# A change to a kernel

A Trainium2 kernel in raw Bass. Each change is traced through the code before it is run; then its result is given, and at the end why.

## The inputs

The reference program's inputs, by name, type and shape:

~~~text
L0_attn_x: float32 [16, 256, 128]
L0_attn_w_qkv: float32 [384, 128]
L0_attn_b_qkv: float32 [384]
L0_attn_w_proj: float32 [128, 128]
L0_attn_b_proj: float32 [128]
L0_attn_pos_independent: float32 [32, 2]
L0_ffn_Wqkv: float32 [6, 128, 3072]
L0_ffn_q_scale: float32 [6, 64]
L0_ffn_k_scale: float32 [6, 64]
L0_ffn_Wo: float32 [6, 1024, 128]
L0_ffn_ln_g: float32 [6, 128]
L0_ffn_ln_b: float32 [6, 128]
L0_ffn_W1: float32 [6, 128, 682]
L0_ffn_b1: float32 [6, 682]
L0_ffn_W2: float32 [6, 341, 128]
L0_ffn_b2: float32 [6, 128]
~~~

## The kernel

This version passes the check below. Parts that the changes do not touch are left out, as marked.

~~~python
from contextlib import ExitStack
import concourse.bass as bass
import numpy as np
from concourse import mybir
F32 = mybir.dt.float32
BF16 = mybir.dt.bfloat16
F32R = mybir.dt.float32r
ALU = mybir.AluOpType
ACT = mybir.ActivationFunctionType
AX = mybir.AxisListType.X
P = 128
B, T, D = 16, 256, 128
TQ = T // P
H = 16
# ... lines 15 to 18 left out
HD = 64
HPC = P // HD
NCH = H // HPC
L = 6
WIN = 32
FI = 341
FC = 3
KB = P + WIN
SPAN = P + KB
S0W = 3 * P
# ... lines 29 to 32 left out
ORDER = [16 * a + r if r < 16 else HD // 2 + 16 * a + r - 16 for a in range(2) for r in range(32)]
C_ID, C_CAUSAL, C_LOCAL, C_COS, C_SIN, C_BLK, C_CEN, C_ONE, C_POS = 0, 128, 512, 800, 1312, 1824, 1952, 2080, 2081
C_N = C_POS + 2 * P
A_Q, A_K, A_V, A_P, A_N = 0, 512, 1024, 1152, 1280
V_BQ, V_BK, V_BV, V_BP, V_POS, V_N = 0, 4, 8, 9, 10, 11
WCH = 2 * P
W_V = NCH * WCH
# ... lines 40 to 46 stand in the diff
F_1 = F_O + NCH * P
F_G = F_1 + 2 * FC * P
F_B = F_G + 1
F_B1 = F_B + 1
F_2 = F_B1 + 2 * FC
F_B2 = F_2 + FC * P
WF_N = F_B2 + 1
def sequence_kernel(nc, x, consts, toeplitz, hope_w, hope_v, attn_w, ffn_w, out):
    with ExitStack() as ctx:
        def sb(name, shape, dt=F32):
            return ctx.enter_context(nc.sbuf_tensor(name, shape, dt))
        def sem(name):
            return ctx.enter_context(nc.semaphore(name))
        stream = sb("stream", [P, B * T])
# ... lines 61 to 64 left out
        wf = sb("wf", [P, WF_N])
        identb = sb("identb", [P, P], BF16)
        causalb = sb("causalb", [P, S0W], BF16)
        localb = sb("localb", [P, SPAN], BF16)
        mean_w = sb("mean_w", [P, P])
        eps = sb("eps", [P, 1])
        dev = sb("dev", [P, T])
        dsq = sb("dsq", [P, T])
        logv = sb("logv", [P, T])
        rstd = sb("rstd", [P, T])
        xn = sb("xn", [P, T])
        first = ExitStack()
        def sb0(name, shape, dt=F32):
            return first.enter_context(nc.sbuf_tensor(name, shape, dt))
# ... lines 79 to 82 left out
        hw = sb0("hw", [P, A_N])
        hbias = sb0("hbias", [P, 8])
        qh = sb0("qh", [P, NC0, T])
        kh = sb0("kh", [P, NC0, T])
# ... lines 87 to 89 left out
        pt0 = sb0("pt0", [P, 2, S0W])
# ... lines 91 to 94 left out
        wh = sb("wh", [P, W_V], F32R)
        wr = sb("wr", [P, W_V], F32R)
        wvh = sb("wvh", [P, NCH * P], F32R)
        wvr = sb("wvr", [P, NCH * P], F32R)
        xh = sb("xh", [P, 2, T], F32R)
        xr = sb("xr", [P, 2, T], F32R)
        cosw = sb("cosw", [P, 2 * T])
        sinw = sb("sinw", [P, 2 * T])
        sq = sb("sq", [P, 2 * T])
# ... lines 104 to 106 left out
        qkr = sb("qkr", [P, 2, 2 * T])
        kr = sb("kr", [P, 2, T])
        lg = sb("lg", [P, T + 4])
        rq = sb("rq", [P, 2, 4])
        nb = sb("nb", [P, 2, 4])
        psum = sb("psum", [P, 2, 4])
        rec = sb("rec", [P, 2, 4])
        pp = sb("pp", [P, 2, HPC, SPAN])
# ... lines 115 to 120 stand in the diff
        b1g = sb("b1g", [P, 2 * FC])
        nh = sb("nh", [P, T], F32R)
        nr = sb("nr", [P, T], F32R)
        xm = sb("xm", [P, T])
        xs2 = sb("xs2", [P, T])
        fval = sb("fval", [P, FC, T])
        fgate = sb("fgate", [P, FC, T])
        fact = sb("fact", [P, FC, T])
# ... lines 129 to 135 stand in the diff
        blk = cst[:, C_BLK:C_BLK + P]
        cen = cst[:, C_CEN:C_CEN + P]
        pos_done = sem("pos_done")
        mean_done = sem("mean_done")
# ... lines 140 to 148 left out
        qk_done = sem("qk_done")
        v_done = sem("v_done")
        s_done = sem("s_done")
        n_done = sem("n_done")
        t_done = sem("t_done")
        pv_done = sem("pv_done")
        y_done = sem("y_done")
        cen_done = sem("cen_done")
        fvar_done = sem("fvar_done")
        b1_done = sem("b1_done")
        w1_done = sem("w1_done")
        w2_done = sem("w2_done")
# ... lines 161 to 168 left out
        pt0_ready = sem("pt0_ready")
# ... lines 170 to 174 left out
        v_ready = sem("v_ready")
        qkc_ready = sem("qkc_ready")
        qkx_ready = sem("qkx_ready")
        kr_ready = sem("kr_ready")
# ... lines 179 to 183 left out
        xm_ready = sem("xm_ready")
        xs2_ready = sem("xs2_ready")
# ... lines 186 to 189 left out
        xnew_ready = sem("xnew_ready")
# ... lines 191 to 200 left out
        sq_ready = sem("sq_ready")
        log2_ready = sem("log2_ready")
        rn_ready = sem("rn_ready")
        p_ready = sem("p_ready")
        pt_ready = sem("pt_ready")
        aot_ready = sem("aot_ready")
        fdsq_ready = sem("fdsq_ready")
        flog_ready = sem("flog_ready")
        frstd_ready = sem("frstd_ready")
        nh_ready = sem("nh_ready")
# ... lines 211 to 216 stand in the diff
        vlow_ready = sem("vlow_ready")
        xr_ready = sem("xr_ready")
        qks_ready = sem("qks_ready")
        qkr_ready = sem("qkr_ready")
        sc_ready = sem("sc_ready")
        nr_ready = sem("nr_ready")
        w1r_ready = sem("w1r_ready")
        fh_ready = sem("fh_ready")
# ... lines 225 to 231 left out
        wo_in = sem("wo_in")
# ... lines 233 to 235 left out
        FIRST = 1
        block = ctx.enter_context(nc.Block())
        def slot(t, n):
            return t[:, bass.ds(n * T, T)]
# ... lines 240 to 248 left out
        def present(p, lag, k0, k1):
            return k0 if p >= lag else k1
        def pipeline(eng, step):
            def sequence(l, s, par, k1, k2, role=None, more=True):
                if role == "first":
                    at = (0, B - 1, B - 2, 1)
                elif role == "second":
                    at = (1, 0, B - 1, 2)
                elif role == "last":
                    at = (B - 1, B - 2, B - 3, 0 if more else None)
                else:
                    at = (s, s - 1, s - 2, s + 1)
# ... lines 261 to 281 left out
        def _(sp):
# ... lines 283 to 287 left out
            sp.dma_start(hv[:, :], hope_v).then_inc(hope_in, 16)
            sp.dma_start(hw[:, :], hope_w).then_inc(hope_in, 16)
            sp.dma_start(cst[:, :], consts).then_inc(consts_in, 16)
            sp.dma_start(toep[:, :], toeplitz).then_inc(toep_in, 16)
            for g in range(1, 4):
                load_x(g).then_inc(x_in, 16)
            sp.dma_start(wa[:, :], attn_w[0]).then_inc(wa_in, 16)
            sp.dma_start(wf[:, F_O:F_1], ffn_w[0, :, F_O:F_1]).then_inc(wo_in, 16)
            sp.dma_start(wf[:, F_1:F_2], ffn_w[0, :, F_1:F_2]).then_inc(w1_in, 16)
            sp.dma_start(wf[:, F_2:WF_N], ffn_w[0, :, F_2:WF_N]).then_inc(w2_in, 16)
            for l in range(1, L):
                sp.wait_ge(low_ready, l * NCH + FIRST)
                sp.wait_ge(vlow_ready, l * 2 + FIRST)
# ... lines 301 to 307 stand in the diff
                sp.wait_ge(b1_ready, l + FIRST)
                sp.dma_start(wf[:, F_1:F_2], ffn_w[l, :, F_1:F_2]).then_inc(w1_in, 16)
                sp.wait_ge(w2_done, l * B + FIRST)
                sp.wait_ge(xnew_ready, l * B + FIRST)
                sp.dma_start(wf[:, F_2:WF_N], ffn_w[l, :, F_2:WF_N]).then_inc(w2_in, 16)
            for g in range(4):
                sp.wait_ge(total_ready, g + 1 + FIRST)
                sp.dma_start(out[g * 4:(g + 1) * 4].rearrange("b p t -> p b t"),
                             skip[:, g * 4 * T:(g + 1) * 4 * T].rearrange("p (b t) -> p b t", t=T)).then_inc(out_in, 16)
            sp.wait_ge(out_in, 64)
        @block.tensor
        def _(pe):
            mm = nc.tensor.matmul
            for own in (pos_done, mean_done, var_done, q0_done, k0_done, v0_done, s0_done, t0_done, pv0_done,
                        aot0_done, y0_done, qk_done, v_done, s_done, n_done, pv_done, t_done, y_done,
                        cen_done, fvar_done, b1_done, w1_done, w2_done):
                pe.sem_inc(own, FIRST)
            def mean(src, e):
                pe.wait_ge(log_ready, e + FIRST)
                mm(FF[:, 0:T], mean_w[:, :], src, start=True, stop=True).then_inc(mean_done, 1)
            def variance(e):
                pe.wait_ge(dsq_ready, e + 1 + FIRST)
                mm(FF[:, 0:T], mean_w[:, :], dsq[:, :], start=True, stop=True).then_inc(var_done, 1)
            def q_project(b, r):
# ... lines 332 to 345 stand in the diff
                pe.wait_ge(setup_ready, 1 + FIRST)
                pe.wait_ge(x0_in, 16)
                mean(slot(stream, 0), 0)
                variance(0)
                pe.wait_ge(hope_in, 32)
                pe.wait_ge(consts_in, 16)
                for c in range(2):
                    last = mm(OO[:, c:c + 1], cst[0:64, C_POS + c * P:C_POS + (c + 1) * P],
# ... lines 354 to 359 left out
            def body(b, prev, nxt):
                def scores0(h):
                    c, s = h // HPC0, STRIP * (h % HPC0)
                    sc = (S0, S1)[h % 2]
# ... lines 364 to 380 left out
                for h in range(H):
# ... lines 382 to 402 left out
                    if prev and h == SLOT_MEAN2:
                        pe.wait_ge(x1_ready, b + FIRST)
                        mean(slot(skip, b - 1), 2 * b)
                    if prev and h == SLOT_VAR2:
                        variance(2 * b)
                    if nxt and h == SLOT_MEAN1:
                        if not prev:
                            pe.wait_ge(x_in, 48)
                        mean(slot(stream, b + 1), 2 * b + 1)
                    if nxt and h == SLOT_VAR1:
                        variance(2 * b + 1)
                    if nxt and h == SLOT_Q0:
                        pe.wait_ge(ln_ready, 2 * b + 2 + FIRST)
                        q_project(b + 1, 0)
# ... lines 417 to 423 stand in the diff
                for i in range(3):
                    last = nc.tensor.transpose(tb[:, i * P:(i + 1) * P], prob0[:, h % 2, i * P:(i + 1) * P], ident)
                last.then_inc(t0_done, 1)
            def values0(b, h):
# ... lines 428 to 430 left out
                pe.wait_ge(pt0_ready, b * H + h + 1 + FIRST)
                o = OO[:, 0:TQ * H * (HD0 + 1)].rearrange("p (t h e) -> p t h e", t=TQ, h=H)
                hh = h % H
                mm(o[:, 0, hh, :], pt0[:, h % 2, 0:P], v0[:, 0, hh, :], start=True, stop=True)
                mm(o[:, 1, hh, :], pt0[:, h % 2, P:2 * P], v0[:, 0, hh, :], start=True, stop=False)
                mm(o[:, 1, hh, :], pt0[:, h % 2, 2 * P:3 * P], v0[:, 1, hh, :], start=False, stop=True)\
# ... lines 437 to 442 left out
            def project(b, e):
                pe.wait_ge(log_ready, e + FIRST)
                pe.wait_ge(aot0_ready, b + 1 + FIRST)
                mm(FF[:, 0:T], hw[:, A_P:A_P + P], aot0[:, :], start=True, stop=True).then_inc(y0_done, 1)
            def finish():
                transposes0(B, -1, True)
                values0(B, -2)
                values0(B, -1)
                output(B - 1)
                project(B - 1, 2 * B - 1)
                pe.wait_ge(x1_ready, B + FIRST)
                mean(slot(skip, B - 1), 2 * B - 1)
                variance(2 * B - 1)
# ... lines 456 to 492 stand in the diff
                    pe.wait_ge(kr_ready, G - 1 + FIRST)
                    for sc in (S0, S1):
                        mm(sc[:, 0:SPAN], identb[:, :], localb[:, :], start=True, stop=False)
                    for i, sc in enumerate((S0, S1)):
                        f = HD * i
                        mm(sc[:, 0:P], qkr[f:f + HD, par, 0:P], kr[f:f + HD, par, 0:P], start=False, stop=False)
                    for i, sc in enumerate((S0, S1)):
                        f = HD * i
# ... lines 501 to 506 stand in the diff
                    if role == "first":
                        pe.wait_ge(vlow_ready, l * 2 + h + 1 + FIRST)
                    if present(p, 4, k0, k1):
                        pe.wait_ge(pt_ready, G - 3 + FIRST)
                    pe.wait_ge(v_ready, 4 * n + g + FIRST)
                    ts, ws = slice(t * P, (t + 1) * P), slice(h * VH, (h + 1) * VH)
# ... lines 513 to 518 stand in the diff
                    pe.wait_ge(ptp_ready, G - 3 + FIRST)
                    pe.wait_ge(aot_ready, G - 4 + FIRST)
                    if p == 4:
                        pe.wait_ge(v_ready, 4 * n + 2 + FIRST)
                    if p == 0:
                        pe.wait_ge(v_ready, 4 * n + FIRST)
                    for i in range(HPC):
                        mm(OO[i * HD:(i + 1) * HD, 0:KB], vs[:, 0, c, i, :], pt[:, par, i, 0, :],
                           start=True, stop=False, skip_group_check=True)
                    for i in range(HPC):
# ... lines 529 to 551 stand in the diff
                    for c in range(2 * FC):
                        last = mm(NV[:, B1_AT + c:B1_AT + c + 1], wf[:, F_1 + c * P:F_1 + (c + 1) * P],
                                  wf[:, F_B:F_B + 1], start=True, stop=True)
                    last.then_inc(b1_done, 1)
                if k0:
                    pe.wait_ge(sq_ready, G + 1 + FIRST)
                    pe.wait_ge(rq_ready, G + FIRST)
                    mm(NV[:, 0:T], blk, sq[:, T:2 * T], start=True, stop=True)
                    for t in range(TQ):
                        last = mm(NV[:, T + 2 * t:T + 2 * t + 2], sq[:, t * P:(t + 1) * P], cst[:, C_BLK:C_BLK + P:HD],
                                  start=True, stop=True)
                    last.then_inc(n_done, 1)
                if role == "second" and p == 7:
                    pe.wait_ge(w1r_ready, l + 1 + FIRST)
                    pe.wait_ge(w2_in, l * 16 + 16)
            def up(m, j):
                pe.wait_ge(nr_ready, m + 1 + FIRST)
                if j:
                    pe.wait_ge(fval_ready, m * FC + j + FIRST)
                for i in range(2):
                    c = (2 * j + i) * P
                    o = FF[:, i * T:(i + 1) * T]
                    mm(o, w1r[:, c:c + P], nh[:, :], start=True, stop=False)
                    mm(o, w1h[:, c:c + P], nr[:, :], start=False, stop=False)
                    last = mm(o, w1h[:, c:c + P], nh[:, :], start=False, stop=True)
                last.then_inc(w1_done, 1)
            pipeline(pe, step)
        @block.vector
        def _(dve):
# ... lines 581 to 586 left out
            def centre(src, e):
                dve.wait_ge(mean_done, e + 1 + FIRST)
                dve.wait_ge(ln_ready, e + FIRST)
                v.tensor_tensor(dev[:, :], src, FF[:, 0:T], ALU.subtract).then_inc(dev_ready, 1)
# ... lines 591 to 596 left out
            v.memset(xs2[:, :], 0.0).then_inc(setup_ready, 1)
            dve.wait_ge(setup_ready, 1 + FIRST)
            centre(slot(stream, 0), 0)
            scale(xn[:, :], 0)
            dve.wait_ge(consts_in, 16)
            v.tensor_copy(identb[:, :], ident).then_inc(casts_ready, 1)
            v.tensor_copy(causalb[:, :], cst[:, C_CAUSAL:C_CAUSAL + S0W]).then_inc(casts_ready, 1)
            v.tensor_copy(localb[:, :], cst[:, C_LOCAL:C_LOCAL + SPAN]).then_inc(casts_ready, 1)
            v.tensor_copy(identr[:, :], ident).then_inc(casts_ready, 1)
            dve.wait_ge(hope_in, 32)
            v.tensor_scalar(hbias[:, 0:4], hv[:, V_BQ:V_BQ + 4], HD0 ** -0.5, cst[:, C_ONE:C_ONE + 1],
                            ALU.mult, ALU.add)
            v.tensor_copy(hbias[:, 4:6], hv[:, V_BK:V_BK + 2])
            dve.wait_ge(pos_done, 1 + FIRST)
            v.tensor_tensor(hbias[:, 6:8], OO[:, 0:2], hv[:, V_BK + 2:V_BK + 4], ALU.add).then_inc(hbias_ready, 1)
            dve.wait_ge(hbias_ready, 1 + FIRST)
            def k_evac(b, r):
# ... lines 614 to 620 stand in the diff
            def body(b, prev, nxt):
                for h in range(H):
                    sc = (S0, S1)[h % 2]
                    dve.wait_ge(s0_done, b * H + h + 1 + FIRST)
                    v.tensor_reduce(nmax0[:, h, 0:1], sc[:, 0:P], AX, ALU.max, negate=True)
                    v.tensor_reduce(nmax0[:, h, 1:2], sc[:, P:S0W], AX, ALU.max, negate=True)\
# ... lines 627 to 629 left out
                    if h == SLOT_Q1:
# ... lines 631 to 633 left out
                        v.tensor_copy(v0[:, :, :, 0:HD0], NV[:, 0:T].rearrange("p (t h e) -> p t h e", t=TQ, h=H))\
# ... lines 635 to 639 left out
                    if prev and h == SLOT_MEAN2:
                        centre(slot(skip, b - 1), 2 * b)
                    if prev and h == SLOT_VAR2 + 1:
                        scale(slot(stream, b - 1), 2 * b)
                    if nxt and h == SLOT_MEAN1:
                        centre(slot(stream, b + 1), 2 * b + 1)
                    if nxt and h == SLOT_VAR1 + 1:
                        scale(xn[:, :], 2 * b + 1)
                    if nxt and h == SLOT_K0:
                        k_evac(b + 1, 0)
            def pt_evac(b, h, prev):
# ... lines 651 to 657 stand in the diff
                o = OO[:, 0:TQ * H * (HD0 + 1)].rearrange("p (k e) -> p k e", e=HD0 + 1)
                v.reciprocal(rec0[:, :], o[:, :, HD0]).then_inc(rec0_ready, 1)
                dve.wait_ge(rec0_ready, b + 1 + FIRST)
                v.tensor_tensor(ao0[:, :, :].rearrange("p t (h e) -> p (t h) e", e=HD0), o[:, :, 0:HD0],
                                rec0[:, :].unsqueeze(2).to_broadcast([P, TQ * H, HD0]), ALU.mult)\
                    .then_inc(ao0_ready, 1)
            def add_x(b):
                dve.wait_ge(y0_done, b + 1 + FIRST)
                v.scalar_tensor_tensor(slot(skip, b), FF[:, 0:T], hv[:, V_BP:V_BP + 1], slot(stream, b),
                                       ALU.add, ALU.add).then_inc(x1_ready, 1)
            def finish():
                pt_evac(B, -1, True)
                normalise(B - 1)
                add_x(B - 1)
                centre(slot(skip, B - 1), 2 * B - 1)
                scale(slot(stream, B - 1), 2 * B - 1)
            attention0(dve, prepare, body, finish)
            def step(l, n, at, p, k0, k1, k2, role, odd):
                G = n * NCH + p
                if role == "first" and p == 0:
# ... lines 678 to 681 left out
                    last.then_inc(tables_ready, 1)
                    dve.wait_ge(tables_ready, l + 1 + FIRST)
                if present(p, 3, k0, k1):
                    dve.wait_ge(p_ready, G - 2 + FIRST)
# ... lines 686 to 696 stand in the diff
                    par = (p - 1) % 2
                    dve.wait_ge(rn_ready, G + FIRST)
                    dve.wait_ge(qkr_ready, G + FIRST)
                    if present(p, 3, k0, k1):
                        dve.wait_ge(s_done, G - 2 + FIRST)
                        dve.wait_ge(p_ready, G - 2 + FIRST)
                    v.scalar_tensor_tensor(kr[:, par, :], NV[:, 0:T], NORM_MAX, qkr[:, par, T:2 * T],
                                           ALU.min, ALU.mult).then_inc(kr_ready, 1)
                    v.tensor_scalar(rq[:, par, :], NV[:, T:T + 4], NORM_MAX, None, ALU.min).then_inc(rq_ready, 1)
                if role == "second" and p == 7:
                    dve.wait_ge(b1_done, l + 1 + FIRST)
                    v.tensor_tensor(b1g[:, :], NV[:, B1_AT:B1_AT + 2 * FC], wf[:, F_B1:F_B1 + 2 * FC], ALU.add)\
                        .then_inc(b1_ready, 1)
                if present(p, 4, k0, k1):
                    dve.wait_ge(sc_ready, G - 3 + FIRST)
                    if present(p, 6, k0, k1):
                        dve.wait_ge(pv_done, G - 5 + FIRST)
# ... lines 714 to 723 stand in the diff
                if present(p, 2, k0, k1):
                    par = p % 2
                    dve.wait_ge(s_done, G - 1 + FIRST)
                    dve.wait_ge(nb_ready, G - 2 + FIRST)
                    nm = S0[:, NM_AT:NM_AT + 4]
                    v.tensor_reduce(nm[:, 0:2], SS[:, :, 0:P], AX, ALU.max, negate=True)
                    v.tensor_reduce(nm[:, 2:4], SS[:, :, P:SPAN], AX, ALU.max, negate=True).then_inc(max_ready, 1)
                    dve.wait_ge(max_ready, G - 1 + FIRST)
                    dve.wait_ge(rq_ready, G - 1 + FIRST)
                    v.tensor_tensor(nb[:, par, :], nm, rq[:, par, :], ALU.mult).then_inc(nb_ready, 1)
                if k0 and p in VSTEP:
                    g = VSTEP.index(p)
                    h, t = g // TQ, g % TQ
                    dve.wait_ge(v_done, 4 * n + g + 1 + FIRST)
                    if k1:
                        dve.wait_ge(pv_done, (n - 1) * NCH + 4 * (h + 1) + FIRST)
                    v.tensor_copy(vs[:, t, 4 * h:4 * (h + 1), :, :].rearrange("p c i e -> p (c i e)"), TT[:, :])\
                        .then_inc(v_ready, 1)
                if role == "second" and p == 5:
                    dve.wait_ge(w1_in, l * 16 + 16)
# ... lines 744 to 757 stand in the diff
                dve.wait_ge(fgate_ready, m * FC + j + 1 + FIRST)
                if j == 0:
                    dve.wait_ge(fh_ready, m + FIRST)
                v.tensor_scalar(fval[:, j, :], FF[:, 0:T], b1g[:, 2 * j:2 * j + 1], None, ALU.add)\
                    .then_inc(fval_ready, 1)
            dve.wait_ge(ln_ready, 2 * B + FIRST)
            v.memset(xh[:, :, :].bitcast(F32), 0.0)
            v.memset(xr[:, :, :].bitcast(F32), 0.0)
            v.memset(pt[:, :, :, 0, P:KB], 0.0).then_inc(clear_ready, 1)
            dve.wait_ge(clear_ready, 1 + FIRST)
            pipeline(dve, step)
            dve.wait_ge(xnew_ready, L * B + FIRST)
            for g in range(4):
                w = B * T // 4
                v.tensor_tensor(skip[:, g * w:(g + 1) * w], stream[:, g * w:(g + 1) * w], skip[:, g * w:(g + 1) * w],
                                ALU.add)\
                    .then_inc(total_ready, 1)
        @block.scalar
        def _(act):
# ... lines 777 to 783 stand in the diff
            def squares(e):
                act.wait_ge(dev_ready, e + 1 + FIRST)
                a(dsq[:, :], dev[:, :], ACT.Square).then_inc(dsq_ready, 1)
            def deviation(e):
                act.wait_ge(var_done, e + 1 + FIRST)
                a(logv[:, :], FF[:, 0:T], ACT.Ln, bias=eps[:, 0:1]).then_inc(log_ready, 1)
                act.wait_ge(log_ready, e + 1 + FIRST)
                a(rstd[:, :], logv[:, :], ACT.Exp, scale=-0.5).then_inc(rstd_ready, 1)
            def q_evac(b, r):
# ... lines 793 to 799 stand in the diff
                squares(0)
                deviation(0)
                act.wait_ge(hbias_ready, 1 + FIRST)
                q_evac(0, 0)
            def body(b, prev, nxt):
                for h in range(H):
                    sc = (S0, S1)[h % 2]
# ... lines 807 to 809 left out
                    a(prob0[:, h % 2, 0:P], sc[:, 0:P], ACT.Exp, bias=nmax0[:, h, 0:1])
                    a(prob0[:, h % 2, P:S0W], sc[:, P:S0W], ACT.Exp, bias=nmax0[:, h, 1:2]).then_inc(p0_ready, 1)
# ... lines 812 to 825 left out
            def out_evac(b):
                act.wait_ge(aot0_done, b + 1 + FIRST)
                a(aot0[:, :], NV[:, 0:T], ACT.Identity, bias=hv[:, V_BV:V_BV + 1]).then_inc(aot0_ready, 1)
# ... lines 829 to 833 left out
            def split(k, c):
                ws = slice(c * WCH, (c + 1) * WCH)
                a(wh[:, ws], wa[:, ws], ACT.Copy).then_inc(high_ready, 1)
            def vsplit(k, h):
                ws = slice(h * VH, (h + 1) * VH)
                a(wvh[:, ws], wa[:, W_V + h * VH:W_V + (h + 1) * VH], ACT.Copy).then_inc(vhigh_ready, 1)
            def shift(m, par, src):
                a(xh[0:HD, par, :], src[0:HD, :], ACT.Copy)
                a(xh[HD:P, par, 1:T], src[HD:P, 0:T - 1], ACT.Copy).then_inc(xh_ready, 1)
            def step(l, n, at, p, k0, k1, k2, role, odd):
                G = n * NCH + p
                if present(p, 1, k0, k1):
                    act.wait_ge(n_done, G + FIRST)
                    act.wait_ge(rn_ready, G - 1 + FIRST)
                    a(lg[:, :], NV[:, 0:T + 4], ACT.Ln).then_inc(log2_ready, 1)
                    act.wait_ge(log2_ready, G + FIRST)
                    a(NV[:, 0:T + 4], lg[:, :], ACT.Exp, scale=-0.5).then_inc(rn_ready, 1)
                if present(p, 4, k0, k1):
                    act.wait_ge(t_done, G - 3 + FIRST)
                    if present(p, 6, k0, k1):
                        act.wait_ge(pv_done, G - 5 + FIRST)
                    a(pt[:, p % 2, :, :, 0:P], TT[:, :].rearrange("p (i t q) -> p i t q", i=HPC, t=TQ), ACT.Copy)\
                        .then_inc(pt_ready, 1)
                if k1 and p == 7:
                    act.wait_ge(fvar_done, n + FIRST)
                    a(logv[:, :], FF[:, T:2 * T], ACT.Ln, bias=eps[:, 0:1]).then_inc(flog_ready, 1)
                    act.wait_ge(flog_ready, n + FIRST)
                    a(rstd[:, :], logv[:, :], ACT.Exp, scale=-0.5).then_inc(frstd_ready, 1)
                if k2 and p == 3:
                    nc.scalar.preload_act_table_set("gelu_and_others")
# ... lines 864 to 870 stand in the diff
                    a(fact[:, :, :], fgate[:, :, :], ACT.Gelu).then_inc(fact_ready, 1)
                if k2 and p == 3:
                    nc.scalar.preload_act_table_set("natural_log_exp_and_others")
                if k1 and p == 6:
                    act.wait_ge(cen_done, n + FIRST)
                    a(dsq[:, :], FF[:, 0:T], ACT.Square).then_inc(fdsq_ready, 1)
                if k2 and p == 0:
                    act.wait_ge(fxn_ready, n - 1 + FIRST)
                    act.wait_ge(w1_done, (n - 2) * FC + FIRST)
                    a(nh[:, :], xn[:, :], ACT.Copy).then_inc(nh_ready, 1)
                if present(p, 2, k0, k1):
                    par = p % 2
                    act.wait_ge(nb_ready, G - 1 + FIRST)
                    if present(p, 4, k0, k1):
                        act.wait_ge(t_done, G - 3 + FIRST)
# ... lines 886 to 892 left out
                    last.then_inc(p_ready, 1)
                if k2 and p < 3:
                    gate(n - 2, p)
                if p == 6 and k0 and at[3] is not None:
                    if k1:
                        act.wait_ge(qk_done, n * NCH + FIRST)
                        act.wait_ge(v_done, 4 * n + FIRST)
                    shift(n + 1, 1 - odd, slot(stream, at[3]))
                if role == "first" and not k1 and p + 1 < NCH:
                    split(p + 1, p + 1)
                if role == "last" and at[3] is not None:
                    if p == 0:
                        act.wait_ge(wa_in, l * 16 + 32)
                    act.wait_ge(qk_done, G + 1 + FIRST)
                    split((l + 1) * NCH + p, p)
# ... lines 908 to 913 stand in the diff
                    a(w1h[:, :], w1g[:, :], ACT.Copy).then_inc(w1h_ready, 1)
                if role == "second" and p == 7:
                    act.wait_ge(b1_ready, l + 1 + FIRST)
                if present(p, 4, k0, k1):
                    c = (p - 4) % NCH
                    act.wait_ge(pv_done, G - 3 + FIRST)
                    if c == 0 and k1:
                        act.wait_ge(y_done, n - 1 + FIRST)
                    a(aot[:, odd if p >= 4 else 1 - odd, c, :], OO[:, 0:T], ACT.Copy).then_inc(aot_ready, 1)
            def gate(m, j):
                act.wait_ge(w1_done, m * FC + j + 1 + FIRST)
                if j == 0:
                    act.wait_ge(fact_ready, m + FIRST)
                a(fgate[:, j, :], FF[:, T:2 * T], ACT.Identity, bias=b1g[:, 2 * j + 1:2 * j + 2])\
                    .then_inc(fgate_ready, 1)
# ... lines 929 to 936 left out
        def _(pool):
# ... lines 938 to 941 left out
            def split(k, c):
                ws = slice(c * WCH, (c + 1) * WCH)
                pool.wait_ge(high_ready, k + 1 + FIRST)
                g.tensor_tensor(wr[:, ws], wa[:, ws], wh[:, ws], ALU.subtract).then_inc(low_ready, 1)
# ... lines 946 to 950 left out
            def shift(m, par, src):
                pool.wait_ge(xh_ready, m + 1 + FIRST)
                g.tensor_tensor(xr[0:HD, par, :], src[0:HD, :], xh[0:HD, par, :], ALU.subtract).then_inc(xr_ready, 1)
                pool.wait_ge(xr_ready, 2 * m + 1 + FIRST)
                g.tensor_tensor(xr[HD:P, par, 1:T], src[HD:P, 0:T - 1], xh[HD:P, par, 1:T], ALU.subtract)\
                    .then_inc(xr_ready, 1)
                pool.wait_ge(xr_ready, 2 * m + 2 + FIRST)
            def step(l, n, at, p, k0, k1, k2, role, odd):
# ... lines 959 to 971 left out
                if present(p, 3, k0, k1):
                    par = (p - 3) % 2
# ... lines 974 to 978 left out
                    last.then_inc(sc_ready, 1)
                if k0:
                    par = p % 2
                    pool.wait_ge(qks_ready, G + 1 + FIRST)
                    if p >= 2 or k1:
                        pool.wait_ge(s_done, G - 1 + FIRST)
                        pool.wait_ge(kr_ready, G - 1 + FIRST)
                    g.tensor_tensor(qkr[:, par, :], qkc[:, par, :], qks[:, par, :], ALU.add).then_inc(qkr_ready, 1)
                if k2 and p == 0:
                    pool.wait_ge(nh_ready, n - 1 + FIRST)
                    g.tensor_tensor(nr[:, :], xn[:, :], nh[:, :], ALU.subtract).then_inc(nr_ready, 1)
                if k2 and p == 3:
                    pool.wait_ge(fact_ready, n - 1 + FIRST)
                    pool.wait_ge(fval_ready, (n - 1) * FC + FIRST)
                    pool.wait_ge(w2_done, n - 2 + FIRST)
                    g.tensor_tensor(fh[:, :, :], fval[:, :, :], fact[:, :, :], ALU.mult).then_inc(fh_ready, 1)
# ... lines 995 to 1002 left out
                if role == "second" and p == 5:
                    pool.wait_ge(w1h_ready, l + 1 + FIRST)
# ... lines 1005 to 1011 left out
            pool.wait_ge(ln_ready, 2 * B + FIRST)
# ... lines 1013 to 1017 left out
def constants():
# ... lines 1019 to 1039 left out
    for k, sc in enumerate((8.0 * scale, 1.0 / scale)):
        at = C_COS + k * T
        c[:, at:at + T] = np.tile((cos * sc).T[ORDER], (2, 1))
        at = C_SIN + k * T
        c[:, at:at + T] = np.tile((sin * sign * sc).T[ORDER], (2, 1))
# ... lines 1045 to 1063 left out
def kernel(**inputs):
# ... lines 1065 to 1074 left out
    for at, bt, k in ((A_Q, V_BQ, 0), (A_K, V_BK, 1)):
# ... lines 1076 to 1093 left out
    for i, (nm, at) in enumerate((("q", order), ("q", partner), ("k", order), ("k", partner))):
        sc = g[f"L0_ffn_{nm}_scale"][:, at]
# ... lines 1096 to 1103 left out
    for j in range(FC):
        e = min(P, FI - j * P)
        for i in range(2):
            at = i * FI + j * P
# ... lines 1108 to 1126 left out
~~~

## The check

Each version is built for the chip and then run in the instruction-level simulator with its race detector on. The run must end, and the outputs must be finite and agree with the reference within bounds. A version can fail by a data race, a semaphore race, a deadlock, NaN or inf, wrong values, a read of memory that it has not written, or a refusal by the build. The simulator fills memory that was never written with NaN and refuses most reads of bytes that still belong to an earlier tile. The race detector takes semaphore waits and drains, with what follows from them, as order. Queue order serves between TensorE's matmuls and transposes, except in the row-tile case below; on another engine it does not order a compute instruction's write after an earlier compute instruction's read, whatever the distance. It also counts as data races, when nothing orders them, two engines on one PSUM bank and 32-partition quadrant, reads included; two matmuls from different row tiles of one tiling mode into one bank and quadrant; and two Pool instructions in which different Q7 cores both read or both write the same 16 partitions, the cores being counted from each operand's start partition. A wait on an engine's compute instruction covers its earlier compute instructions. Most reads of SBUF or PSUM bytes last written under another tensor's name are refused, padding included.

## Change 1, to the kernel above

~~~diff
--- before.py
+++ after.py
@@ -40,7 +40,8 @@
 W_SC = W_V + NCH * P
 WA_N = W_SC + 4
 VH = NCH * P // 2
-VSTEP = (1, 2, 5, 6)
+VSTEP = (0, 3, 5, 7)
+LATER = {p + 1: g + 1 for g, p in enumerate(VSTEP[:-1])}
 B1_AT = 2 * P + 16
 NM_AT = SPAN + 32
 F_O = 0
@@ -115,6 +116,7 @@
         pt = sb("pt", [P, 2, HPC, TQ, KB])
         vs = sb("vs", [P, TQ, NCH, HPC, HD])
         aot = sb("aot", [P, 2, NCH, T])
+        wo = sb("wo", [P, NCH * P])
         w1g = sb("w1g", [P, 2 * FC * P])
         w1h = sb("w1h", [P, 2 * FC * P], F32R)
         w1r = sb("w1r", [P, 2 * FC * P], F32R)
@@ -129,7 +131,7 @@
         fh = sb("fh", [P, FC, T])
         def bank(name):
             return ctx.enter_context(nc.psum_tensor(name, [P, 512], F32))
-        QK0, QK1, NV, TT, OO, FF = [bank(n) for n in ("QK0", "QK1", "NV", "TT", "OO", "FF")]
+        QK, YY, NV, TT, OO, FF = [bank(n) for n in ("QK", "YY", "NV", "TT", "OO", "FF")]
         SS = ctx.enter_context(nc.psum_tensor("SS", [P, 2, 512], F32))
         S0, S1 = SS[:, 0, :], SS[:, 1, :]
         ident = cst[:, C_ID:C_ID + P]
@@ -211,6 +213,7 @@
         w1h_ready = sem("w1h_ready")
         fgate_ready = sem("fgate_ready")
         fact_ready = sem("fact_ready")
+        wo_ready = sem("wo_ready")
         high0_ready = sem("high0_ready")
         bias0_ready = sem("bias0_ready")
         low_ready = sem("low_ready")
@@ -301,7 +304,7 @@
                 sp.wait_ge(tables_ready, l + FIRST)
                 sp.wait_ge(sinw_ready, l + FIRST)
                 sp.dma_start(wa[:, :], attn_w[l]).then_inc(wa_in, 16)
-                sp.wait_ge(y_done, l * B + FIRST)
+                sp.wait_ge(wo_ready, l + FIRST)
                 sp.dma_start(wf[:, F_O:F_1], ffn_w[l, :, F_O:F_1]).then_inc(wo_in, 16)
                 sp.wait_ge(w1g_ready, l + FIRST)
                 sp.wait_ge(b1_done, l + FIRST)
@@ -332,14 +335,14 @@
                 pe.wait_ge(k0_ready, 2 * b + r + FIRST)
                 for i in range(2):
                     c = 2 * r + i
-                    last = mm(QK1[:, i * T:(i + 1) * T], hw[:, A_Q + c * P:A_Q + (c + 1) * P], xn[:, :],
+                    last = mm(YY[:, i * T:(i + 1) * T], hw[:, A_Q + c * P:A_Q + (c + 1) * P], xn[:, :],
                               start=True, stop=True)
                 last.then_inc(q0_done, 1)
             def k_project(b, r):
                 pe.wait_ge(q0_ready, 2 * b + r + 1 + FIRST)
                 for i in range(2):
                     c = 2 * r + i
-                    last = mm(QK1[:, i * T:(i + 1) * T], hw[:, A_K + c * P:A_K + (c + 1) * P], xn[:, :],
+                    last = mm(YY[:, i * T:(i + 1) * T], hw[:, A_K + c * P:A_K + (c + 1) * P], xn[:, :],
                               start=True, stop=True)
                 last.then_inc(k0_done, 1)
             def prepare():
@@ -417,7 +420,7 @@
                     if nxt and h == SLOT_K0:
                         k_project(b + 1, 0)
             def transposes0(b, h, prev):
-                tb = (TT, QK0)[h % 2]
+                tb = (TT, QK)[h % 2]
                 pe.wait_ge(p0_ready, b * H + h + 1 + FIRST)
                 if prev or h >= 2:
                     pe.wait_ge(pt0_ready, b * H + h - 1 + FIRST)
@@ -456,37 +459,6 @@
             attention0(pe, prepare, body, finish)
             def step(l, n, at, p, k0, k1, k2, role, odd):
                 G = n * NCH + p
-                if k0:
-                    w, qk = p * WCH, (QK0, QK1)[p % 2]
-                    if role == "first":
-                        pe.wait_ge(low_ready, l * NCH + p + 1 + FIRST)
-                    if p == 0:
-                        pe.wait_ge(xr_ready, 2 * n + 2 + FIRST)
-                    pe.wait_ge(sq_ready, G - 1 + FIRST)
-                    for i in range(2):
-                        c = w + i * P
-                        o = qk[:, i * T:(i + 1) * T]
-                        mm(o, wr[:, c:c + P], xh[:, odd, :], start=True, stop=False)
-                        mm(o, wh[:, c:c + P], xr[:, odd, :], start=False, stop=False)
-                        last = mm(o, wh[:, c:c + P], xh[:, odd, :], start=False, stop=True)
-                    last.then_inc(qk_done, 1)
-                if k2 and p == 4:
-                    pe.wait_ge(fh_ready, n - 1 + FIRST)
-                    for j in range(FC):
-                        last = mm(FF[:, 0:T], wf[:, F_2 + j * P:F_2 + (j + 1) * P], fh[:, j, :],
-                                  start=(j == 0), stop=(j == FC - 1))
-                    last.then_inc(w2_done, 1)
-                if present(p, 4, k0, k1):
-                    pe.wait_ge(sc_ready, G - 3 + FIRST)
-                    pe.wait_ge(pt_ready, G - 4 + FIRST)
-                    if k0 and p - 1 in VSTEP:
-                        pe.wait_ge(v_ready, 4 * n + VSTEP.index(p - 1) + 1 + FIRST)
-                    for i in range(HPC):
-                        for t in range(TQ):
-                            k, at_key = TQ * i + t, KB * t
-                            last = nc.tensor.transpose(TT[:, k * P:(k + 1) * P],
-                                                       pp[:, p % 2, i, at_key:at_key + P], ident)
-                    last.then_inc(t_done, 1)
                 if present(p, 2, k0, k1):
                     par = p % 2
                     pe.wait_ge(p_ready, G - 2 + FIRST)
@@ -501,6 +473,47 @@
                         last = mm(sc[:, P:SPAN], qkr[f:f + HD, par, P:T], kr[f:f + HD, par, P - WIN:T],
                                   start=False, stop=True)
                     last.then_inc(s_done, 1)
+                if k0:
+                    w, qk = p * WCH, QK
+                    if role == "first":
+                        pe.wait_ge(low_ready, l * NCH + p + 1 + FIRST)
+                    if p == 0:
+                        pe.wait_ge(xr_ready, 2 * n + 2 + FIRST)
+                    pe.wait_ge(sq_ready, G + FIRST)
+                    for i in range(2):
+                        c = w + i * P
+                        o = qk[:, i * T:(i + 1) * T]
+                        mm(o, wr[:, c:c + P], xh[:, odd, :], start=True, stop=False)
+                        mm(o, wh[:, c:c + P], xr[:, odd, :], start=False, stop=False)
+                        last = mm(o, wh[:, c:c + P], xh[:, odd, :], start=False, stop=True)
+                    last.then_inc(qk_done, 1)
+                if present(p, 4, k0, k1):
+                    pe.wait_ge(sc_ready, G - 3 + FIRST)
+                    pe.wait_ge(pt_ready, G - 4 + FIRST)
+                    if k0 and p in LATER:
+                        pe.wait_ge(v_ready, 4 * n + LATER[p] + FIRST)
+                    elif p == 0:
+                        pe.wait_ge(v_ready, 4 * n + FIRST)
+                    for i in range(HPC):
+                        for t in range(TQ):
+                            k, at_key = TQ * i + t, KB * t
+                            last = nc.tensor.transpose(TT[:, k * P:(k + 1) * P],
+                                                       pp[:, p % 2, i, at_key:at_key + P], ident)
+                    last.then_inc(t_done, 1)
+                if k2 and p == 4:
+                    pe.wait_ge(fh_ready, n - 1 + FIRST)
+                    for j in range(FC):
+                        last = mm(FF[:, 0:T], wf[:, F_2 + j * P:F_2 + (j + 1) * P], fh[:, j, :],
+                                  start=(j == 0), stop=(j == FC - 1))
+                    last.then_inc(w2_done, 1)
+                if k2 and p < 3:
+                    up(n - 2, p)
+                if k1 and p == 6:
+                    pe.wait_ge(xs2_ready, n + FIRST)
+                    mm(FF[:, 0:T], cen, xs2[:, :], start=True, stop=True).then_inc(cen_done, 1)
+                if k1 and p == 7:
+                    pe.wait_ge(fdsq_ready, n + FIRST)
+                    mm(FF[:, T:2 * T], mean_w[:, :], dsq[:, :], start=True, stop=True).then_inc(fvar_done, 1)
                 if k0 and p in VSTEP:
                     g = VSTEP.index(p)
                     h, t = g // TQ, g % TQ
@@ -513,6 +526,18 @@
                     mm(TT[:, :], xh[:, odd, ts], wvr[:, ws], start=True, stop=False)
                     mm(TT[:, :], xr[:, odd, ts], wvh[:, ws], start=False, stop=False)
                     mm(TT[:, :], xh[:, odd, ts], wvh[:, ws], start=False, stop=True).then_inc(v_done, 1)
+                if present(p, 5, k0, k1):
+                    c = (p - 5) % NCH
+                    pe.wait_ge(aot_ready, G - 4 + FIRST)
+                    if c == 0:
+                        if role == "first":
+                            pe.wait_ge(wo_ready, l + 1 + FIRST)
+                        if k1:
+                            pe.wait_ge(xs2_ready, n + FIRST)
+                    last = mm(YY[:, 0:T], wo[:, c * P:(c + 1) * P], aot[:, odd if p >= 5 else 1 - odd, c, :],
+                              start=(c == 0), stop=(c == NCH - 1))
+                    if c == NCH - 1:
+                        last.then_inc(y_done, 1)
                 if present(p, 4, k0, k1):
                     par, c = p % 2, (p - 4) % NCH
                     pe.wait_ge(pt_ready, G - 3 + FIRST)
@@ -529,23 +554,6 @@
                         last = mm(OO[i * HD:(i + 1) * HD, P:T], vs[:, 1, c, i, :], pt[:, par, i, 1, 0:P],
                                   start=False, stop=True, skip_group_check=True)
                     last.then_inc(pv_done, 1)
-                if k1 and p == 5:
-                    if role == "second":
-                        pe.wait_ge(wo_in, l * 16 + 16)
-                    pe.wait_ge(xnew_ready, n - 1 + FIRST)
-                    pe.wait_ge(aot_ready, n * NCH + FIRST)
-                    for c in range(NCH):
-                        last = mm(FF[:, 0:T], wf[:, F_O + c * P:F_O + (c + 1) * P], aot[:, 1 - odd, c, :],
-                                  start=(c == 0), stop=(c == NCH - 1))
-                    last.then_inc(y_done, 1)
-                if k1 and p == 6:
-                    pe.wait_ge(xs2_ready, n + FIRST)
-                    mm(FF[:, 0:T], cen, xs2[:, :], start=True, stop=True).then_inc(cen_done, 1)
-                if k1 and p == 7:
-                    pe.wait_ge(fdsq_ready, n + FIRST)
-                    mm(FF[:, T:2 * T], mean_w[:, :], dsq[:, :], start=True, stop=True).then_inc(fvar_done, 1)
-                if k2 and p < 3:
-                    up(n - 2, p)
                 if role == "second" and p == 6:
                     pe.wait_ge(w1_in, l * 16 + 16)
                     pe.wait_ge(rq_ready, G + FIRST)
@@ -614,7 +622,7 @@
                 dve.wait_ge(k0_done, 2 * b + r + 1 + FIRST)
                 for i in range(2):
                     c = 2 * r + i
-                    last = v.tensor_scalar(kh[:, c, :], QK1[:, i * T:(i + 1) * T], hbias[:, 4 + c:5 + c], None, ALU.add)
+                    last = v.tensor_scalar(kh[:, c, :], YY[:, i * T:(i + 1) * T], hbias[:, 4 + c:5 + c], None, ALU.add)
                 last.then_inc(k0_ready, 1)
             def prepare():
                 k_evac(0, 0)
@@ -651,7 +659,7 @@
                 dve.wait_ge(t0_done, b * H + h + 1 + FIRST)
                 if prev or h >= 2:
                     dve.wait_ge(pv0_done, b * H + h - 1 + FIRST)
-                v.tensor_copy(pt0[:, h % 2, :], (TT, QK0)[h % 2][:, 0:S0W]).then_inc(pt0_ready, 1)
+                v.tensor_copy(pt0[:, h % 2, :], (TT, QK)[h % 2][:, 0:S0W]).then_inc(pt0_ready, 1)
             def normalise(b):
                 dve.wait_ge(pv0_done, b * H + H + FIRST)
                 dve.wait_ge(aot0_done, b + FIRST)
@@ -686,11 +694,23 @@
                     if present(p, 5, k0, k1):
                         dve.wait_ge(sc_ready, G - 4 + FIRST)
                     v.reciprocal(rec[:, (p - 3) % 2, :], psum[:, (p - 3) % 2, :]).then_inc(rec_ready, 1)
+                if k2 and p == 5:
+                    dve.wait_ge(w2_done, n - 1 + FIRST)
+                    v.scalar_tensor_tensor(slot(stream, at[2]), FF[:, 0:T], wf[:, F_B2:F_B2 + 1], xm[:, :],
+                                           ALU.add, ALU.add).then_inc(xnew_ready, 1)
+                if k1 and p == 5:
+                    dve.wait_ge(y_done, n + FIRST)
+                    dve.wait_ge(xnew_ready, n - 1 + FIRST)
+                    x = slot(stream, at[1])
+                    v.tensor_tensor(xm[:, :], YY[:, 0:T], x, ALU.add).then_inc(xm_ready, 1)
+                    v.tensor_tensor(xs2[0:HD, :], YY[0:HD, 0:T], x[0:HD, :], ALU.add)
+                    v.tensor_tensor(xs2[HD:P, 1:T], YY[HD:P, 0:T - 1], x[HD:P, 0:T - 1], ALU.add)\
+                        .then_inc(xs2_ready, 1)
                 if k0:
                     dve.wait_ge(qk_done, G + 1 + FIRST)
                     if p >= 2 or k1:
                         dve.wait_ge(qkr_ready, G - 1 + FIRST)
-                    qk = (QK0, QK1)[p % 2]
+                    qk = QK
                     v.tensor_tensor(qkc[:, p % 2, :], qk[:, :], cosw[:, :], ALU.mult).then_inc(qkc_ready, 1)
                     v.stream_shuffle(qkx[:, p % 2, :], qk[:, :], SWAP).then_inc(qkx_ready, 1)
                 if present(p, 1, k0, k1):
@@ -714,10 +734,6 @@
                     v.transpose(pt[P - WIN:P, p % 2, :, 0, P:KB], pp[0:WIN, p % 2, :, P:KB]).then_inc(ptp_ready, 1)
                 if k2 and 1 <= p <= 3:
                     value(n - 2, p - 1)
-                if k2 and p == 5:
-                    dve.wait_ge(w2_done, n - 1 + FIRST)
-                    v.scalar_tensor_tensor(slot(stream, at[2]), FF[:, 0:T], wf[:, F_B2:F_B2 + 1], xm[:, :],
-                                           ALU.add, ALU.add).then_inc(xnew_ready, 1)
                 if k2 and p == 0:
                     dve.wait_ge(frstd_ready, n - 1 + FIRST)
                     v.tensor_tensor(xn[:, :], FF[:, 0:T], rstd[:, :], ALU.mult).then_inc(fxn_ready, 1)
@@ -744,14 +760,6 @@
                     dve.wait_ge(w1r_ready, l + FIRST)
                     v.tensor_scalar(w1g[:, :], wf[:, F_1:F_G], wf[:, F_G:F_G + 1], None, ALU.mult)\
                         .then_inc(w1g_ready, 1)
-                if k1 and p == 5:
-                    dve.wait_ge(y_done, n + FIRST)
-                    dve.wait_ge(xnew_ready, n - 1 + FIRST)
-                    x = slot(stream, at[1])
-                    v.tensor_tensor(xm[:, :], FF[:, 0:T], x, ALU.add).then_inc(xm_ready, 1)
-                    v.tensor_tensor(xs2[0:HD, :], FF[0:HD, 0:T], x[0:HD, :], ALU.add)
-                    v.tensor_tensor(xs2[HD:P, 1:T], FF[HD:P, 0:T - 1], x[HD:P, 0:T - 1], ALU.add)\
-                        .then_inc(xs2_ready, 1)
                 if role == "second" and p == 7:
                     dve.wait_ge(w2_in, l * 16 + 16)
             def value(m, j):
@@ -777,7 +785,7 @@
             a = nc.scalar.activation
             for own in (dsq_ready, log_ready, rstd_ready, q0_ready, p0_ready, aot0_ready, high_ready, vhigh_ready,
                         xh_ready, sq_ready, log2_ready, rn_ready, p_ready, pt_ready, aot_ready, fdsq_ready,
-                        flog_ready, frstd_ready, nh_ready, w1h_ready, fgate_ready, fact_ready):
+                        flog_ready, frstd_ready, nh_ready, w1h_ready, fgate_ready, fact_ready, wo_ready):
                 act.sem_inc(own, FIRST)
             nc.scalar.preload_act_table_set("natural_log_exp_and_others")
             act.wait_ge(setup_ready, 1 + FIRST)
@@ -793,7 +801,7 @@
                 act.wait_ge(q0_done, 2 * b + r + 1 + FIRST)
                 for i in range(2):
                     c = 2 * r + i
-                    last = a(qh[:, c, :], QK1[:, i * T:(i + 1) * T], ACT.Identity, bias=hbias[:, c:c + 1],
+                    last = a(qh[:, c, :], YY[:, i * T:(i + 1) * T], ACT.Identity, bias=hbias[:, c:c + 1],
                              scale=HD0 ** -0.5)
                 last.then_inc(q0_ready, 1)
             def prepare():
@@ -864,7 +872,7 @@
                 if k0:
                     act.wait_ge(qkx_ready, G + 1 + FIRST)
                     act.wait_ge(n_done, G + FIRST)
-                    a(sq[:, :], (QK0, QK1)[p % 2][:, :], ACT.Square).then_inc(sq_ready, 1)
+                    a(sq[:, :], QK[:, :], ACT.Square).then_inc(sq_ready, 1)
                 if k2 and p == 3:
                     act.wait_ge(fgate_ready, (n - 1) * FC + FIRST)
                     act.wait_ge(fh_ready, n - 2 + FIRST)
@@ -908,6 +916,11 @@
                     if p in (3, 7):
                         act.wait_ge(v_done, 4 * n + 2 * (p // 4 + 1) + FIRST)
                         vsplit((l + 1) * 2 + p // 4, p // 4)
+                if role == "first" and p == 4:
+                    act.wait_ge(wo_in, l * 16 + 16)
+                    if k1:
+                        act.wait_ge(y_done, n + FIRST)
+                    a(wo[:, :], wf[:, F_O:F_1], ACT.Copy).then_inc(wo_ready, 1)
                 if role == "second" and p == 5:
                     act.wait_ge(w1g_ready, l + 1 + FIRST)
                     act.wait_ge(w1_done, (n - 1) * FC + FIRST)
~~~

### Trace

1. The diff, in order.
 - `VSTEP` becomes (0, 3, 5, 7), with `LATER` = {1:1, 4:2, 6:3}.
 - New SBUF tensor `wo` [128, 1024] F32, 4 KiB per partition.
 - Bank QK0 becomes `QK` and QK1 becomes `YY`.
 - New semaphore `wo_ready`. SP reloads `wf[F_O:F_1]` after `wo_ready` instead of `y_done`.
 - Phase-0 uses are renamed.
 - The PE step is reordered: scores, QK, transposes, w2, up, cen, fvar, V, a one-chunk-per-step output projection into YY, PV, norms.
 - DVE does xnew and xm/xs2 near the start of its step. Act squares from `QK` and copies `wo` at p = 4 of role first.

2. Space. `wo` adds 4 KiB. Large printed tensors are stream 16 KiB, aot 16, wh and wr 16, fval to fh 12, vs 8, wf about 8.6. With skip, cst and wa estimated, the total is near 190 KiB against about 208 KiB. Some declarations are left out, so no exact sum can be formed. `wo` moves later tensors up. `xs2`, cleared before phase 0, only moves away from the phase-0 region.

3. One QK bank: can chunk G overwrite QK while chunk G-1 is read? PE waits `sq_ready, G + FIRST`, the square of chunk G-1. Act issued that square after `qkx_ready` for the same chunk, and qkx follows qkc on DVE. At G = 1 PE needs one square; at G = 8 it needs eight. All three readers are covered. The square's own waits in act step G-1 are `n_done` G-1 and DVE's reads, which PE's steps up to G-1 have supplied. Closed.

4. Scores now come before QK. They need `p_ready` G-2 and `kr_ready` G-1, both products of the other engines' step G-1. Their bank readers are covered by `p_ready`: exp waits `nb_ready`, so DVE's use of `nm` is also over. The moved sq wait guarded nothing here.

5. TT bank, transposes against V.
 - V runs at p = 0, 3, 5, 7 after `pt_ready` G-3, that is, after act evacuated this step's transposes.
 - The next transposes run at p = 1, 4, 6 and the next 0. They wait `v_ready` 4n+1, 4n+2, 4n+3 and, through `elif p == 0`, 4n with the next n.
 - Sequence 0 has no transposes before p = 4; V at p = 3 waits `v_ready` 1.
 - The tail at p = 0 also takes the `elif` branch. In the tail p = 1 takes neither branch, and no V ran there.
 - The phase-0 evacuation of TT precedes `ln_ready` 2B, which Pool waits for before its phase-2 steps. PE at p = 0 has waited `xr_ready` 2.
 No two engines meet in TT.

6. Can V at p = 0 overwrite a `vs` half still in use? DVE waits `pv_done` (n-1)·8+4 for g = 0: chunks 0 to 3 of the previous sequence, the last done at p = 7. PV at p = 0..3 reads chunks 4 to 7, the other half. For g = 2 at p = 5 it waits (n-1)·8+8, chunk 7, done at p = 3. PV at p = 4 needs 4n+2, whose second part is V at p = 3; at p = 0 it needs 4n. These match the new steps.

7. V weights. In role last, act splits half 0 at p = 3 after `v_done` 4n+2 and half 1 at p = 7 after 4n+4. Those V matmuls now run in the very same steps. PE needs for them `pt_ready` (earlier in act's step) and `v_ready` of the previous g, so there is no cycle. At n = 0 PE needs `vlow_ready` 1 already at p = 0. Pool's layer-0 vsplit lines are left out. Act's printed step has none for role first, so the high halves seem to come before the pipeline; the position of Pool's low half is not settled by print.

8. Up moved ahead of V, y and PV: deadlock?
 - At p = 0 up waits `nr_ready`, which follows nh, fxn and frstd. DVE does fxn before its V copy in that step, and before fxn it needs `qk_done`, kr inputs, `sc_ready` and `pv_done` G-5. Act before nh needs `t_done` G-3, and the transposes precede up on PE. Pool before nr needs `s_done` G-1, also earlier.
 - At p = 1 up waits `fval_ready` m·3+1. DVE's `value` at p = 1 waits for `gate` of p = 0, which needs up of p = 0 and the exp of step 0. That exp needs scores of step 0. p = 2 is alike.
 Nothing waits for a PE instruction behind up.

9. Output projection. Chunk G-5 waits `aot_ready` G-4. The first chunk is c = 0 at p = 5 with parity `odd`; c = 3..7 run at p = 0..4 of the next sequence with `1 - odd`. The act writer uses `odd` for p ≥ 4, so at p = 4 it writes c = 0 of the other parity. The counts agree: c = 7 at p = 4 increments `y_done` to n for sequence n-1, and DVE waits n at p = 5. YY holds just this group, so no other `first_mm` clears its bits; the Trainium skill's PSUM page confines that clearing to the bank written.

10. YY reuse. PE's c = 0 at p = 5 restarts the bank while DVE may be reading sequence n-1. `if k1: pe.wait_ge(xs2_ready, n + FIRST)` closes it: xs2's increment sits on the third read. DVE reaches it at the start of step p = 5, needing `y_done` n and `w2_done` n-1, both from p = 4, plus step G-1 products. At n = 0 phase-0 readers are behind the `ln_ready` and xh chains.

11. Removed waits from the old y block: `wo_in`, `xnew_ready` n-1 and `aot_ready` n·8. The first moved to act. The second protected FF[0:T] from overwriting before xnew's read; cen at p = 6 now writes FF first. It waits `xs2_ready` n, and DVE issued xnew before xs2 and waited `xnew_ready` n-1 before xm. FF stays ordered. The third is replaced per chunk.

12. xs2's old reader cen of n-2 precedes the new `y_done` n on PE, where, as the Trainium skill's TensorE page says, matmuls complete in program order. xm is rewritten only after `xnew_ready` n-1.

13. `wo`. Act writes it at p = 4 of role first after `wo_in` l·16+16 and `y_done` n, so layer l-1's chunk 7 has been read. Is that circular? PE's y at p = 4 wants `aot_ready` G-4, given in act step p = 3, and precedes PV. The w2 ahead of it wants `fh_ready`, from p = 3. No. PE's c = 0 waits `wo_ready` l+1. SP reloads for layer l after `wo_ready` l, meaning act finished reading the previous weights. SP's preceding waits are met before act waits for that load. Act waits for full multiples of 16, with a single DMA in flight on that semaphore. Operands are F32 SBUF and F32 PSUM, legal for matmul.

14. Weighing: no printed line shows a fault. The riskiest new access is chunk 0 in YY against DVE's reads, closed by the `xs2_ready` wait. The remaining risk is the unseen Pool vsplit at layer 0. The forecast is a pass.

Verdict before the run: it passes the check (chance of passing: 85 in 100).

### Result

The version passed the check.

## Why change 1 passed

A near version deadlocked:

~~~text
DeadlockException: Deadlock detected!
simulate(): machine quiescent with 29 timeline(s) still parked — deadlock:
  core 0 I-12391: parked on SemWait { wait: SyncWait { sync_type: semaphore, id: 118, ant_name: Some("cen_done"), wait_mode: sem_ge_imm, wait_value: Some(97), wait_reg: None }, receive_overhead_ns: 8 }
  core 0 I-135: parked on SemWait { wait: SyncWait { sync_type: semaphore, id: 153, ant_name: Some("total_ready"), wait_mode: sem_ge_imm, wait_value: Some(2), wait_reg: None }, receive_overhead_ns: 0 }
[cut]
~~~

From that version to this one (the hunks that bear on the fault; 7 others are left out):

~~~diff
--- before.py
+++ after.py
@@ -132,5 +132,5 @@
         def bank(name):
             return ctx.enter_context(nc.psum_tensor(name, [P, 512], F32))
-        QK0, QK1, NV, TT, OO, FF = [bank(n) for n in ("QK0", "QK1", "NV", "TT", "OO", "FF")]
+        QK, YY, NV, TT, OO, FF = [bank(n) for n in ("QK", "YY", "NV", "TT", "OO", "FF")]
         SS = ctx.enter_context(nc.psum_tensor("SS", [P, 2, 512], F32))
         S0, S1 = SS[:, 0, :], SS[:, 1, :]
@@ -475,10 +475,10 @@
                     last.then_inc(s_done, 1)
                 if k0:
-                    w, qk = p * WCH, (QK0, QK1)[p % 2]
+                    w, qk = p * WCH, QK
                     if role == "first":
                         pe.wait_ge(low_ready, l * NCH + p + 1 + FIRST)
                     if p == 0:
                         pe.wait_ge(xr_ready, 2 * n + 2 + FIRST)
-                    pe.wait_ge(sq_ready, G - 1 + FIRST)
+                    pe.wait_ge(sq_ready, G + FIRST)
                     for i in range(2):
                         c = w + i * P
@@ -535,6 +535,6 @@
                         if k1:
                             pe.wait_ge(xs2_ready, n + FIRST)
-                    last = mm(OO[:, T:2 * T], wo[:, c * P:(c + 1) * P], aot[:, odd if p >= 5 else 1 - odd, c, :],
-                              start=(c == 0), stop=(c == NCH - 1), skip_group_check=True)
+                    last = mm(YY[:, 0:T], wo[:, c * P:(c + 1) * P], aot[:, odd if p >= 5 else 1 - odd, c, :],
+                              start=(c == 0), stop=(c == NCH - 1))
                     if c == NCH - 1:
                         last.then_inc(y_done, 1)
@@ -701,10 +701,9 @@
                 if k1 and p == 5:
                     dve.wait_ge(y_done, n + FIRST)
-                    dve.wait_ge(aot_ready, G - 4 + FIRST)
                     dve.wait_ge(xnew_ready, n - 1 + FIRST)
                     x = slot(stream, at[1])
-                    v.tensor_tensor(xm[:, :], OO[:, T:2 * T], x, ALU.add).then_inc(xm_ready, 1)
-                    v.tensor_tensor(xs2[0:HD, :], OO[0:HD, T:2 * T], x[0:HD, :], ALU.add)
-                    v.tensor_tensor(xs2[HD:P, 1:T], OO[HD:P, T:2 * T - 1], x[HD:P, 0:T - 1], ALU.add)\
+                    v.tensor_tensor(xm[:, :], YY[:, 0:T], x, ALU.add).then_inc(xm_ready, 1)
+                    v.tensor_tensor(xs2[0:HD, :], YY[0:HD, 0:T], x[0:HD, :], ALU.add)
+                    v.tensor_tensor(xs2[HD:P, 1:T], YY[HD:P, 0:T - 1], x[HD:P, 0:T - 1], ALU.add)\
                         .then_inc(xs2_ready, 1)
                 if k0:
@@ -874,5 +873,5 @@
                     act.wait_ge(qkx_ready, G + 1 + FIRST)
                     act.wait_ge(n_done, G + FIRST)
-                    a(sq[:, :], (QK0, QK1)[p % 2][:, :], ACT.Square).then_inc(sq_ready, 1)
+                    a(sq[:, :], QK[:, :], ACT.Square).then_inc(sq_ready, 1)
                 if k2 and p == 3:
                     act.wait_ge(fgate_ready, (n - 1) * FC + FIRST)
~~~

The weakest place is the tail, n = 96, where `k0` is false and `k1` true. DVE's block at `p == 5` must wait only for counts that the tail still produces. Here it waits `y_done` 96, and PE supplies it: `present(p, 5, k0, k1)` is `k1` at p = 4, so c = 7 runs after `aot_ready` G-4 = 768.

The near version also had `dve.wait_ge(aot_ready, G - 4 + FIRST)`. At G = 773 it asks for 769 increments. Act's last evacuation is at tail p = 3, because `present(p, 4, k0, k1)` is `k0` from p = 4, so only 768 come. DVE stops, `xs2_ready` lacks its last increment, and PE never issues the last `cen`. The message shows `cen_done` parked at 97 = 96 + `FIRST`, and the output stage parked on `total_ready`. It does not print the DVE wait, so that link comes from counting the code.

The wait kept DVE's read of `OO[:, T:2 * T]` from act's read of `OO[:, 0:T]`, since the checker counts two engines in one bank and quadrant. With the sum in `YY`, it is unneeded. The bank comes from merging the QK pair, which `pe.wait_ge(sq_ready, G + FIRST)` keeps sound. The deciding rule, that a wait needs a count someone produces, comes from the code.

On a chip. No chip run of this version is shown, and a pass in the simulator leaves that open.

The trace in hindsight. The forecast was right. Steps 3, 9 and 10 carry it: single QK bank, `y_done` count, YY restart behind `xs2_ready`. Step 9's count also holds in the tail, but neither it nor step 10 ran n = 96 at p = 5, the trip that killed the near version.

Step 2 says "wf about 8.6". `WF_N` is 2185, so 8740 bytes, 8.5 KiB; nothing depends on it. The other numbers recount correctly, among them `LATER`, `pv_done` (n-1)·8+4 and `wo_ready` l+1.

Step 2's total rested on estimates of unprinted tensors; the build settles that it fits. Step 7 left Pool's layer-0 `vlow_ready` open on unseen lines; the pass settles that it arrives for V at p = 0.

To carry over. When a software pipeline's stage gains or loses a wait, count that semaphore's increments in the drain trip too, where `k0` is false: a threshold growing with G can exceed the total ever produced. Moving a result to its own PSUM bank can make such a wait unnecessary.
